# Pairwise-interaction (FM2) term reworked: products over pairs of batch tiles on the Vector engine, summation moved to the Scalar engine

A Trainium2 kernel in raw Bass, reviewed for correctness before it was run.

## The reference

~~~python
import numpy as np
import jax
import jax.numpy as jnp
def _softmax(x, axis=-1):
    return jax.nn.softmax(x, axis=axis)
def _gelu(x):
    return jax.nn.gelu(x, approximate=True)
def _silu(x):
    return jax.nn.silu(x)
def _sigmoid(x):
    return jax.nn.sigmoid(x)
def _layernorm(x, axis=-1, eps=1e-05):
    m = jnp.mean(x, axis=axis, keepdims=True)
    v = jnp.var(x, axis=axis, keepdims=True)
    return (x - m) / jnp.sqrt(v + eps)
def _scatter_add(tgt, idx, src, axis=0):
    return tgt.at[idx].add(src)
def _segment_sum(src, seg, n):
    return jax.ops.segment_sum(src, seg, n)
kernel_name = 'mk_rec_standalone_d1_rec_r8_a0e561'
def setup_inputs(seed: int=0):
    np.random.seed(seed)
    _w = jnp.asarray
    def _rec_inputs():
        import jax
        import jax.numpy as jnp
        _rk = jax.random.key(seed)
        r_X_dense = -0.000171701 + 0.999137 * jax.random.normal(jax.random.fold_in(_rk, 1), (1024, 13), jnp.float32)
        r_X_sparse = jnp.stack([jax.random.randint(jax.random.fold_in(jax.random.fold_in(_rk, 2), 0), (1024,), 1, 1000, jnp.int32), jax.random.randint(jax.random.fold_in(jax.random.fold_in(_rk, 2), 1), (1024,), 0, 7999, jnp.int32), jax.random.randint(jax.random.fold_in(jax.random.fold_in(_rk, 2), 2), (1024,), 7, 7999, jnp.int32), jax.random.randint(jax.random.fold_in(jax.random.fold_in(_rk, 2), 3), (1024,), 2, 7999, jnp.int32), jax.random.randint(jax.random.fold_in(jax.random.fold_in(_rk, 2), 4), (1024,), 1, 1000, jnp.int32), jax.random.randint(jax.random.fold_in(jax.random.fold_in(_rk, 2), 5), (1024,), 4, 1000, jnp.int32), jax.random.randint(jax.random.fold_in(jax.random.fold_in(_rk, 2), 6), (1024,), 2, 7991, jnp.int32), jax.random.randint(jax.random.fold_in(jax.random.fold_in(_rk, 2), 7), (1024,), 1, 7998, jnp.int32), jax.random.randint(jax.random.fold_in(jax.random.fold_in(_rk, 2), 8), (1024,), 4, 7999, jnp.int32), jax.random.randint(jax.random.fold_in(jax.random.fold_in(_rk, 2), 9), (1024,), 0, 1000, jnp.int32), jax.random.randint(jax.random.fold_in(jax.random.fold_in(_rk, 2), 10), (1024,), 2, 999, jnp.int32), jax.random.randint(jax.random.fold_in(jax.random.fold_in(_rk, 2), 11), (1024,), 0, 1000, jnp.int32), jax.random.randint(jax.random.fold_in(jax.random.fold_in(_rk, 2), 12), (1024,), 1, 1000, jnp.int32), jax.random.randint(jax.random.fold_in(jax.random.fold_in(_rk, 2), 13), (1024,), 0, 1000, jnp.int32), jax.random.randint(jax.random.fold_in(jax.random.fold_in(_rk, 2), 14), (1024,), 1, 1000, jnp.int32), jax.random.randint(jax.random.fold_in(jax.random.fold_in(_rk, 2), 15), (1024,), 1, 1000, jnp.int32), jax.random.randint(jax.random.fold_in(jax.random.fold_in(_rk, 2), 16), (1024,), 1, 1000, jnp.int32), jax.random.randint(jax.random.fold_in(jax.random.fold_in(_rk, 2), 17), (1024,), 9, 1000, jnp.int32), jax.random.randint(jax.random.fold_in(jax.random.fold_in(_rk, 2), 18), (1024,), 2, 1000, jnp.int32), jax.random.randint(jax.random.fold_in(jax.random.fold_in(_rk, 2), 19), (1024,), 4, 1000, jnp.int32), jax.random.randint(jax.random.fold_in(jax.random.fold_in(_rk, 2), 20), (1024,), 0, 7999, jnp.int32), jax.random.randint(jax.random.fold_in(jax.random.fold_in(_rk, 2), 21), (1024,), 6, 1000, jnp.int32), jax.random.randint(jax.random.fold_in(jax.random.fold_in(_rk, 2), 22), (1024,), 0, 1000, jnp.int32), jax.random.randint(jax.random.fold_in(jax.random.fold_in(_rk, 2), 23), (1024,), 2, 7997, jnp.int32), jax.random.randint(jax.random.fold_in(jax.random.fold_in(_rk, 2), 24), (1024,), 3, 7999, jnp.int32), jax.random.randint(jax.random.fold_in(jax.random.fold_in(_rk, 2), 25), (1024,), 0, 7997, jnp.int32)], axis=1)
        return (r_X_dense, r_X_sparse)
    r_X_dense, r_X_sparse = _rec_inputs()
    def _L0_rec_setup():
        import jax, jax.numpy as jnp
        import numpy as np
        F = 26
        V_FIELD = 1000
        V = F * V_FIELD
        D_EMB = 16
        DNN_IN = F * F * D_EMB
        H1, H2 = (256, 128)
        BS = 512
        NUM_DENSE = 13
        EPS = 1e-05
        def _bn(x, g, b):
            m = jnp.mean(x, axis=0)
            v = jnp.var(x, axis=0)
            return (x - m) * jax.lax.rsqrt(v + EPS) * g + b
        key = jax.random.key(seed)
        ks = jax.random.split(key, 16)
        def n(k, shape, s=0.05):
            return jax.random.normal(k, shape, dtype=jnp.float32) * s
        return {'X_sparse': jax.random.randint(ks[0], (BS, F), 0, V_FIELD, dtype=jnp.int32), 'X_dense': jax.random.normal(ks[1], (BS, NUM_DENSE), dtype=jnp.float32), 'fm1_emb': n(ks[2], (V, 1)), 'bias': jnp.zeros((1,), jnp.float32), 'fm1_dense_W': n(ks[3], (1, NUM_DENSE)), 'fm1_dense_b': jnp.zeros((1,), jnp.float32), 'emb_tables': n(ks[4], (F, V, D_EMB)), 'dense_W': n(ks[5], (DNN_IN, NUM_DENSE)), 'dense_b': jnp.zeros((DNN_IN,), jnp.float32), 'W1': n(ks[6], (H1, DNN_IN)), 'b1': jnp.zeros((H1,), jnp.float32), 'g1': jnp.ones((H1,), jnp.float32), 'beta1': jnp.zeros((H1,), jnp.float32), 'W2': n(ks[7], (H2, H1)), 'b2': jnp.zeros((H2,), jnp.float32), 'g2': jnp.ones((H2,), jnp.float32), 'beta2': jnp.zeros((H2,), jnp.float32), 'Wout': n(ks[8], (1, H2)), 'bout': jnp.zeros((1,), jnp.float32)}
    _L0_rec_all = _L0_rec_setup()
    _L0_rec_in = {k: v for k, v in _L0_rec_all.items() if k in ('fm1_emb', 'bias', 'fm1_dense_W', 'fm1_dense_b', 'emb_tables', 'dense_W', 'dense_b', 'W1', 'b1', 'g1', 'beta1', 'W2', 'b2', 'g2', 'beta2', 'Wout', 'bout')}
    del _L0_rec_all
    return {'r_X_dense': r_X_dense, 'r_X_sparse': r_X_sparse, 'L0_rec_fm1_emb': _L0_rec_in['fm1_emb'], 'L0_rec_bias': _L0_rec_in['bias'], 'L0_rec_fm1_dense_W': _L0_rec_in['fm1_dense_W'], 'L0_rec_fm1_dense_b': _L0_rec_in['fm1_dense_b'], 'L0_rec_emb_tables': _L0_rec_in['emb_tables'], 'L0_rec_dense_W': _L0_rec_in['dense_W'], 'L0_rec_dense_b': _L0_rec_in['dense_b'], 'L0_rec_W1': _L0_rec_in['W1'], 'L0_rec_b1': _L0_rec_in['b1'], 'L0_rec_g1': _L0_rec_in['g1'], 'L0_rec_beta1': _L0_rec_in['beta1'], 'L0_rec_W2': _L0_rec_in['W2'], 'L0_rec_b2': _L0_rec_in['b2'], 'L0_rec_g2': _L0_rec_in['g2'], 'L0_rec_beta2': _L0_rec_in['beta2'], 'L0_rec_Wout': _L0_rec_in['Wout'], 'L0_rec_bout': _L0_rec_in['bout']}
def reference(r_X_dense, r_X_sparse, L0_rec_fm1_emb, L0_rec_bias, L0_rec_fm1_dense_W, L0_rec_fm1_dense_b, L0_rec_emb_tables, L0_rec_dense_W, L0_rec_dense_b, L0_rec_W1, L0_rec_b1, L0_rec_g1, L0_rec_beta1, L0_rec_W2, L0_rec_b2, L0_rec_g2, L0_rec_beta2, L0_rec_Wout, L0_rec_bout):
    import jax
    import jax.numpy as jnp
    def _L0_rec_ref(X_sparse, X_dense, fm1_emb, bias, fm1_dense_W, fm1_dense_b, emb_tables, dense_W, dense_b, W1, b1, g1, beta1, W2, b2, g2, beta2, Wout, bout):
        import jax, jax.numpy as jnp
        import numpy as np
        F = 26
        V_FIELD = 1000
        V = F * V_FIELD
        D_EMB = 16
        DNN_IN = F * F * D_EMB
        H1, H2 = (256, 128)
        BS = 512
        NUM_DENSE = 13
        EPS = 1e-05
        def _bn(x, g, b):
            m = jnp.mean(x, axis=0)
            v = jnp.var(x, axis=0)
            return (x - m) * jax.lax.rsqrt(v + EPS) * g + b
        offsets = (jnp.arange(F, dtype=X_sparse.dtype) * V_FIELD)[None, :]
        X = X_sparse + offsets
        fm1 = jnp.sum(fm1_emb[X], axis=1) + bias
        fm1 = fm1 + X_dense @ fm1_dense_W.T + fm1_dense_b
        E = emb_tables[:, X, :]
        A = jnp.transpose(E, (1, 0, 2, 3))
        P = A * jnp.swapaxes(A, 1, 2)
        mask = jnp.triu(jnp.ones((F, F), jnp.float32), 1)
        fm2 = jnp.einsum('bijd,ij->b', P, mask)[:, None]
        dnn = A.reshape(A.shape[0], DNN_IN)
        dnn = dnn + jax.nn.relu(X_dense @ dense_W.T + dense_b)
        h = jax.nn.relu(_bn(dnn @ W1.T + b1, g1, beta1))
        h = jax.nn.relu(_bn(h @ W2.T + b2, g2, beta2))
        out = h @ Wout.T + bout
        return jax.nn.sigmoid(fm1 + fm2 + out)
    y = _L0_rec_ref(r_X_sparse, r_X_dense, L0_rec_fm1_emb, L0_rec_bias, L0_rec_fm1_dense_W, L0_rec_fm1_dense_b, L0_rec_emb_tables, L0_rec_dense_W, L0_rec_dense_b, L0_rec_W1, L0_rec_b1, L0_rec_g1, L0_rec_beta1, L0_rec_W2, L0_rec_b2, L0_rec_g2, L0_rec_beta2, L0_rec_Wout, L0_rec_bout)
    return y
_drawn_inputs = setup_inputs
def setup_inputs(seed=0):
    import zlib
    import numpy as np
    out = dict(_drawn_inputs(seed))
    spreads = {'L0_rec_dense_b': (0.0, 0.1),
     'L0_rec_b1': (0.0, 0.8),
     'L0_rec_g1': (1.0, 0.2),
     'L0_rec_beta1': (0.0, 0.588),
     'L0_rec_b2': (0.0, 0.8),
     'L0_rec_g2': (1.0, 0.581),
     'L0_rec_beta2': (0.0, 0.669)}
    factors = {}
    for name, (base, spread) in spreads.items():
        noise = np.random.default_rng([zlib.crc32(name.encode()), seed]).standard_normal(out[name].shape)
        drawn = base * np.exp(spread * noise) if base else spread * noise
        out[name] = jnp.asarray(drawn.astype(out[name].dtype))
    for name, factor in factors.items():
        out[name] = (out[name] * factor).astype(out[name].dtype)
    return out
~~~

## The kernel before

This version passed the check below.

~~~python
import concourse.bass as bass
from concourse import mybir
from contextlib import ExitStack
P = 128
B = 1024
NBT = B // P
HALF = NBT // 2
HB = B // 2
F = 26
V = F * 1000
D_EMB = 16
ROW = F * D_EMB
TROW = ROW + 1
K1 = F * ROW
H1, H2 = 256, 128
NHT = H1 // P
NDENSE = 13
DR = NDENSE + 1
EPS = 1e-5
NKT = -(-K1 // P)
NU = 2 * NKT
PARTS = 3
SPLIT_K = PARTS * PARTS * DR
FM1_COL = K1
DW = K1 + 8
DXP = 8
D_FIRST = 8 * P
D1C = (DW - D_FIRST) // DXP
D_MORE = 8 * P
SQ = F // 2
SPLITS = (("d", 0, 2 * P), ("x", 0, HB), ("x", HB, B), ("d", 2 * P, D_FIRST))
REST_REM = (-3, 0)
REST_PART = (-2, 0)
NA, NX, NXT, NWRAW, NW = 3, 4, 4, 4, 4
KPC = 2
NCH = -(-NKT // KPC)
R_AHEAD, T_AHEAD = 4, 2
W_AHEAD = 10
PIECES = 37
H1_ACT, H1_DVE = ((0, 0), (0, 1), (1, 1)), ((1, 0),)
C_B1, C_G1, C_BETA1, C_B2, C_G2, C_BETA2, C_WOUT, C_BIAS, C_BOUT = 0, 2, 4, 6, 7, 8, 9, 10, 11
C_MASK, NPAR = 12, 16
def segments(kt):
    k, end, out = kt * P, min((kt + 1) * P, K1), []
    while k < end:
        f, c = divmod(k, ROW)
        n = min(end - k, ROW - c)
        out.append((f, c, k - kt * P, n))
        k += n
    return out
def width(kt):
    return min(P, K1 - kt * P)
def first_unit(f):
    return 2 * (f * ROW // P)
def last_unit(f):
    return 2 * (((f + 1) * ROW - 1) // P) + 1
def fm2_rows(v):
    out = []
    for f in range(1, F):
        a = first_unit(f)
        b = first_unit(f + 1) if f + 1 < F else NU
        if a <= v < b:
            n = b - a
            out += [(f, t) for t in range(NBT * (v - a) // n, NBT * (v - a + 1) // n)]
    return out
def fm2_count(f, t):
    return (f - 1) * NBT + t + 1
def keeps_at(v):
    out = []
    if v in (3, 4):
        out.append((0, v - 3))
    for f, t in fm2_rows(v - 1):
        if t % HALF == HALF - 1:
            out.append((f, t // HALF))
    return out
def recommender(nc, table, w1t, x0, d0, d1, xs, params, w2t, parts, out):
    f32, f32r, bf16, i32 = mybir.dt.float32, mybir.dt.float32r, mybir.dt.bfloat16, mybir.dt.int32
    ALU = mybir.AluOpType
    ACT = mybir.ActivationFunctionType
    AX = mybir.AxisListType
    ctx = ExitStack()
    with ctx:
        def sb(name, shape, dt):
            return ctx.enter_context(nc.sbuf_tensor(name, shape, dt))
        def pb(name, shape, dt):
            return ctx.enter_context(nc.psum_tensor(name, shape, dt))
        def sem(name):
            return ctx.enter_context(nc.semaphore(name))
        gath = sb("gath", [P, NA, NBT, TROW], f32)
        kept = sb("kept", [P, NBT, SQ, SQ, D_EMB], f32)
        x = sb("x", [P, NX, HALF, P], f32)
        xhi = sb("xhi", [P, NXT, HB], f32r)
        xlo = sb("xlo", [P, NXT, HB], f32r)
        wraw = sb("wraw", [P, NWRAW, KPC * H1], f32)
        whi = sb("whi", [P, NW, KPC * H1], f32r)
        wlo = sb("wlo", [P, NW, KPC * H1], f32r)
        dense = sb("dense", [P, DW], bf16)
        xd = sb("xd", [P, B], bf16)
        prod = sb("prod", [P, 2, SQ * D_EMB], f32)
        fm2 = sb("fm2", [P, NBT, PIECES], f32)
        fm1 = sb("fm1", [P, F, NBT], f32)
        idx = sb("idx", [P, F, NBT], i32)
        par = sb("par", [P, NPAR], f32)
        w2 = sb("w2", [P, NHT, H2], f32)
        ident = sb("ident", [P, P], f32)
        stats = sb("stats", [P, NHT + 1, 2, 6], f32)
        mv = sb("mv", [P, NHT + 1, 2], f32)
        bn = sb("bn", [P, 8, NHT + 1], f32)
        fin = sb("fin", [P, 6, NBT], f32)
        warm = sb("warm", [P, 3], f32)
        kept_flat = kept[:].rearrange("p a b c d -> p (a b c d)")
        def room(at, n):
            return kept_flat[:, at:at + n]
        raw = {"x": room(0, B), "d": room(1024, D_FIRST)}
        rem = {"x": room(2048, B), "d": room(3072, D_FIRST)}
        head = {"x": room(4096, B // 2).bitcast(bf16), "d": room(4608, D_FIRST // 2).bitcast(bf16)}
        mid = {"x": room(5120, B // 2).bitcast(bf16), "d": room(5632, D_FIRST // 2).bitcast(bf16)}
        part = dense[:, D_FIRST:D_FIRST + PARTS * D1C].rearrange("p (j c) -> p j c", j=PARTS)
        left_at = D_FIRST + (PARTS + 1) * D1C // 2 * 2
        left = dense[:, left_at:left_at + 2 * D1C].bitcast(f32)
        xi = room(14336, F * NBT).bitcast(i32)
        of = room(14592, F * NBT).bitcast(i32)
        xf = room(14848, F * NBT)
        neg = room(15104, F * NBT)
        h1 = room(0, NHT * B).rearrange("p (t b) -> p t b", t=NHT)
        h2 = room(2048, B)
        acc = [[pb(f"acc{t}{g}", [P, HB], f32) for g in range(2)] for t in range(NHT)]
        rps = [pb(f"rps{i}", [P, HALF, P], f32) for i in range(2)]
        tps = [pb(f"tps{i}", [P, HB], f32) for i in range(2)]
        x0_in, d0_in, d1_in, xs_in, par_in, par2_in = (
            sem(n) for n in ("x0_in", "d0_in", "d1_in", "xs_in", "par_in", "par2_in"))
        idx_ready, offs_ready, part_ready, rest_ready, parts_out = (
            sem(n) for n in ("idx_ready", "offs_ready", "part_ready", "rest_ready", "parts_out"))
        head_done, rem_done, mid_done, split_done = (
            sem(n) for n in ("head_done", "rem_done", "mid_done", "split_done"))
        dense_more_in, dense_rest_in = sem("dense_more_in"), sem("dense_rest_in")
        w_in = [sem(f"w_in{i}") for i in range(NWRAW)]
        gathered = [[sem(f"gathered{i}_{g}") for g in range(2)] for i in range(NA)]
        ident0, ident_ready = sem("ident0"), sem("ident_ready")
        r_done, x_done, t_done, hi_done, lo_done, mm_done = (
            sem(n) for n in ("r_done", "x_done", "t_done", "hi_done", "lo_done", "mm_done"))
        whi_done, wlo_done = sem("whi_done"), sem("wlo_done")
        fm2_done, prod_done, keep_done, fm1_done = sem("fm2_done"), sem("prod_done"), sem("keep_done"), sem("fm1_done")
        step_done, warm_ready, std_done, l2_done, h2_done, logit_done = (
            sem(n) for n in ("step_done", "warm_ready", "std_done", "l2_done", "h2_done", "logit_done"))
        h1_done = [[sem(f"h1_done{t}{g}") for g in range(2)] for t in range(NHT)]
        var_done, norm_done, sum_done, y_done, y_out = (
            sem(n) for n in ("var_done", "norm_done", "sum_done", "y_done", "y_out"))
        block = ctx.enter_context(nc.Block())
        def keep_count(f):
            return 2 * (f + 1)
        @block.sync
        def _(sp):
            sp.dma_start(xi, xs).then_inc(xs_in, 16)
            sp.dma_start(raw["x"][0:SPLIT_K, :], x0).then_inc(x0_in, 16)
            for c in range(NWRAW):
                sp.dma_start(wraw[:, c, :], w1t[c]).then_inc(w_in[c], 16)
            sp.dma_start(w2[:], w2t).then_inc(par2_in, 16)
            def load_w(c):
                sp.wait_ge(wlo_done, c - NWRAW + 1)
                sp.dma_start(wraw[:, c % NWRAW, :], w1t[c]).then_inc(w_in[c % NWRAW], 16)
            load_w(NWRAW)
            sp.wait_ge(part_ready, PARTS)
            sp.dma_start(parts.rearrange("j r g c -> (r g) j c"), part[0:DR * DXP, :, :]).then_inc(parts_out, 16)
            sp.wait_ge(parts_out, 16)
            rows = parts.rearrange("j r g c -> (j r) (g c)")
            for a, b, done in ((0, D_MORE, dense_more_in), (D_MORE, DW - D_FIRST, dense_rest_in)):
                for i in range(PARTS):
                    at = i * PARTS * DR
                    sp.dma_start(dense[at:at + PARTS * DR, D_FIRST + a:D_FIRST + b], rows[:, a:b]).then_inc(done, 16)
                load_w(NWRAW + (1 if a == 0 else 2))
            for c in range(NWRAW + 3, NCH):
                load_w(c)
            sp.wait_ge(y_done, 1)
            sp.dma_start(out, fin[:, 5, :]).then_inc(y_out, 16)
            sp.wait_ge(y_out, 16)
        @block.gpsimd
        def _(pool):
            nc.gpsimd.iota(of, pattern=[[V // F, F], [0, NBT]], base=0, channel_multiplier=0).then_inc(offs_ready, 1)
            nc.gpsimd.memset(ident[:], 0.0).then_inc(ident0, 1)
            pool.wait_ge(ident0, 1)
            nc.gpsimd.affine_select(out=ident[:], in_=ident[:], compare_op=ALU.not_equal, fill=1.0, base=0,
                                    pattern=[[-1, P]], channel_multiplier=1).then_inc(ident_ready, 1)
            chunk = 0
            pool.wait_ge(idx_ready, 1)
            for f in range(F + NA):
                while chunk < NCH and (f >= F or KPC * 2 * chunk <= f * 2 * ROW // P - 5):
                    if chunk >= NW:
                        pool.wait_ge(mm_done, 2 * KPC * (chunk - NW + 1))
                    pool.wait_ge(whi_done, chunk + 1)
                    nc.gpsimd.tensor_tensor(wlo[:, chunk % NW, :], wraw[:, chunk % NWRAW, :],
                                            whi[:, chunk % NW, :].bitcast(f32), ALU.subtract).then_inc(wlo_done, 1)
                    chunk += 1
                if f >= NA:
                    old = f - NA
                    pool.wait_ge(x_done, last_unit(old) + 1)
                    pool.wait_ge(keep_done, keep_count(old))
                    nc.gpsimd.tensor_copy(fm1[:, old, :], gath[:, old % NA, :, ROW]).then_inc(fm1_done, 1)
                if f < F:
                    if f >= NA:
                        pool.wait_ge(fm1_done, f - NA + 1)
                    for t in range(NBT):
                        nc.gpsimd.indirect_dma_start(
                            gath[:, f % NA, t, :], None, table,
                            bass.IndirectOffsetOnAxis(ap=idx[:, f, t:t + 1], axis=0)).then_inc(gathered[f % NA][t // HALF], 16)
        @block.scalar
        def _(act):
            def make_whi(c):
                act.wait_ge(w_in[c % NWRAW], 16 * (c // NWRAW + 1))
                if c >= NW:
                    act.wait_ge(mm_done, 2 * KPC * (c - NW + 1))
                nc.scalar.copy(whi[:, c % NW, :], wraw[:, c % NWRAW, :]).then_inc(whi_done, 1)
            def keep(f, g):
                tiles = slice(g * HALF, (g + 1) * HALF)
                src = gath[:, f % NA, tiles, 0:ROW].rearrange("p b (t d) -> p b t d", d=D_EMB)
                if f >= 1:
                    act.wait_ge(fm2_done, fm2_count(f, g * HALF + HALF - 1))
                if f == 0:
                    act.wait_ge(gathered[0][g], 16 * HALF)
                    act.wait_ge(split_done, len(SPLITS))
                    act.wait_ge(idx_ready, 1)
                if f < SQ:
                    last = nc.scalar.copy(kept[:, tiles, f, :, :], src[:, :, SQ:F, :])
                    if f + 1 < SQ:
                        last = nc.scalar.copy(kept[:, tiles, f + 1:SQ, f, :], src[:, :, f + 1:SQ, :])
                elif f + 1 < F:
                    c = f - SQ
                    last = nc.scalar.copy(kept[:, tiles, c + 1:SQ, c, :], src[:, :, f + 1:F, :])
                else:
                    last = act.nop()
                last.then_inc(keep_done, 1)
            act.dma_start(par[:], params).then_inc(par_in, 16)
            act.dma_start(raw["d"][0:SPLIT_K, :], d0).then_inc(d0_in, 16)
            act.dma_start(left[0:DR * DXP, :], d1).then_inc(d1_in, 16)
            act.wait_ge(warm_ready, 1)
            nc.scalar.activation(warm[:, 1:2], warm[:, 0:1], ACT.Sqrt)
            def split_head(n):
                of_, a, b = SPLITS[n]
                act.wait_ge(x0_in if of_ == "x" else d0_in, 16)
                nc.scalar.copy(head[of_][0:SPLIT_K, a:b], raw[of_][0:SPLIT_K, a:b]).then_inc(head_done, 1)
            def split_mid(n):
                of_, a, b = SPLITS[n]
                act.wait_ge(rem_done, n + 1)
                nc.scalar.copy(mid[of_][0:SPLIT_K, a:b], rem[of_][0:SPLIT_K, a:b]).then_inc(mid_done, 1)
            def rest_part(j):
                if j == 0:
                    act.wait_ge(d1_in, 16)
                else:
                    act.wait_ge(rest_ready, j)
                nc.scalar.copy(part[0:DR * DXP, j, :], left[0:DR * DXP, :]).then_inc(part_ready, 1)
            for n in range(len(SPLITS) + 1):
                if n < len(SPLITS):
                    split_head(n)
                if n >= 1:
                    split_mid(n - 1)
            make_whi(0)
            rest_part(0)
            make_whi(1)
            chunk = 2
            for s in range(-R_AHEAD, NU):
                while chunk < NCH and 2 * KPC * chunk - W_AHEAD <= s:
                    make_whi(chunk)
                    chunk += 1
                u = s + T_AHEAD
                if 0 <= u < NU:
                    w = width(u // 2)
                    act.wait_ge(t_done, u + 1)
                    if u >= NXT:
                        act.wait_ge(mm_done, u - NXT + 1)
                    nc.scalar.copy(xhi[0:w, u % NXT, :], tps[u % 2][0:w, :]).then_inc(hi_done, 1)
                if s in REST_PART:
                    rest_part(1 + REST_PART.index(s))
                for f, g in keeps_at(s + R_AHEAD):
                    keep(f, g)
            act.wait_ge(var_done, 1)
            nc.scalar.activation(bn[:, 1, 0:NHT], bn[:, 0, 0:NHT], ACT.Sqrt).then_inc(std_done, 1)
            act.wait_ge(norm_done, 1)
            act.wait_ge(fm2_done, fm2_count(F - 1, NBT - 1))
            for t, g in H1_ACT:
                nc.scalar.activation(h1[:, t, g * HB:(g + 1) * HB], acc[t][g][:], ACT.Relu, bias=bn[:, 6, t:t + 1],
                                     scale=bn[:, 5, t:t + 1]).then_inc(h1_done[t][g], 1)
            act.wait_ge(var_done, 2)
            nc.scalar.activation(bn[:, 1, NHT:NHT + 1], bn[:, 0, NHT:NHT + 1], ACT.Sqrt).then_inc(std_done, 1)
            nc.scalar.activation(warm[:, 2:3], warm[:, 0:1], ACT.Sigmoid)
            act.wait_ge(norm_done, 2)
            for g in range(2):
                nc.scalar.activation(h2[:, g * HB:(g + 1) * HB], rps[g][:].rearrange("p a b -> p (a b)"), ACT.Relu,
                                     bias=bn[:, 6, NHT:NHT + 1], scale=bn[:, 5, NHT:NHT + 1]).then_inc(h2_done, 1)
            act.wait_ge(sum_done, 1)
            nc.scalar.activation(fin[:, 5, :], fin[:, 4, :], ACT.Sigmoid).then_inc(y_done, 1)
        @block.vector
        def _(dve):
            steps = [0]
            def link(ins):
                steps[0] += 1
                ins.then_inc(step_done, 1)
                dve.wait_ge(step_done, steps[0])
            nc.vector.memset(warm[:, 0:1], 1.0).then_inc(warm_ready, 1)
            def split_rem(n):
                of_, a, b = SPLITS[n]
                m = C_MASK + (0 if of_ == "x" else 2)
                dve.wait_ge(head_done, n + 1)
                nc.vector.scalar_tensor_tensor(
                    out=rem[of_][0:SPLIT_K, a:b], in0=head[of_][0:SPLIT_K, a:b], scalar=par[0:SPLIT_K, m:m + 1],
                    in1=raw[of_][0:SPLIT_K, a:b], op0=ALU.mult, op1=ALU.add).then_inc(rem_done, 1)
            def split_last(n):
                of_, a, b = SPLITS[n]
                m = C_MASK + (1 if of_ == "x" else 3)
                dve.wait_ge(mid_done, n + 1)
                nc.vector.scalar_tensor_tensor(
                    out={"x": xd, "d": dense}[of_][0:SPLIT_K, a:b], in0=mid[of_][0:SPLIT_K, a:b],
                    scalar=par[0:SPLIT_K, m:m + 1], in1=rem[of_][0:SPLIT_K, a:b], op0=ALU.mult,
                    op1=ALU.add).then_inc(split_done, 1)
            def rest_rem(j):
                dve.wait_ge(part_ready, j + 1)
                rows = left[0:DR * DXP, :]
                nc.vector.tensor_tensor(rows, rows, part[0:DR * DXP, j, :], ALU.subtract).then_inc(rest_ready, 1)
            dve.wait_ge(xs_in, 16)
            dve.wait_ge(offs_ready, 1)
            link(nc.vector.tensor_tensor(xf, xi, of, ALU.add))
            link(nc.vector.tensor_scalar(neg, xf, 0.0, float(V), ALU.is_lt, ALU.mult))
            link(nc.vector.tensor_tensor(xf, xf, neg, ALU.add))
            nc.vector.tensor_scalar(idx[:].rearrange("p f t -> p (f t)"), xf, 0.0, float(V - 1), ALU.max,
                                    ALU.min).then_inc(idx_ready, 1)
            dve.wait_ge(par_in, 16)
            for n in range(len(SPLITS) + 1):
                if n < len(SPLITS):
                    split_rem(n)
                if n >= 1:
                    split_last(n - 1)
            products = [0]
            def product(f, t, piece, a, b):
                i = products[0]
                products[0] += 1
                if i >= 2:
                    dve.wait_ge(prod_done, i - 1)
                o = prod[:, i % 2, 0:a.shape[1] * D_EMB].rearrange("p (n d) -> p n d", d=D_EMB)
                nc.vector.scalar_tensor_tensor(out=o, in0=a, scalar=1.0, in1=b, op0=ALU.mult, op1=ALU.mult,
                                               accum_out=fm2[:, t, piece:piece + 1]).then_inc(prod_done, 1)
                return i + 1
            def interact(f, t):
                a = gath[:, f % NA, t, 0:ROW].rearrange("p (t d) -> p t d", d=D_EMB)
                dve.wait_ge(keep_done, keep_count(f - 1) - 1 + t // HALF)
                if f < SQ:
                    product(f, t, f - 1, a[:, 0:f, :], kept[:, t, f, 0:f, :])
                else:
                    c = f - SQ
                    piece = SQ - 1 + (2 * c - 1 if c else 0)
                    product(f, t, piece, a[:, 0:SQ, :], kept[:, t, 0:SQ, c, :])
                    if c:
                        product(f, t, piece + 1, a[:, SQ:f, :], kept[:, t, c, 0:c, :])
                dve.wait_ge(prod_done, products[0])
                dve.sem_inc(fm2_done, 1)
            for s in range(-R_AHEAD, NU):
                if s in REST_REM:
                    rest_rem(REST_REM.index(s))
                u = s + R_AHEAD
                if u < NU:
                    kt, g = divmod(u, 2)
                    dve.wait_ge(r_done, u + 1)
                    if u >= NX:
                        dve.wait_ge(t_done, u - NX + 1)
                    for f, c, o, n in segments(kt):
                        dve.wait_ge(gathered[f % NA][g], 16 * HALF * (f // NA + 1))
                        last = nc.vector.scalar_tensor_tensor(
                            out=x[:, u % NX, :, o:o + n], in0=rps[u % 2][:, :, o:o + n], scalar=0.0,
                            in1=gath[:, f % NA, g * HALF:(g + 1) * HALF, c:c + n], op0=ALU.max, op1=ALU.add)
                    last.then_inc(x_done, 1)
                    for f, t in fm2_rows(u):
                        interact(f, t)
                u = s + T_AHEAD
                if 0 <= u < NU:
                    w = width(u // 2)
                    dve.wait_ge(hi_done, u + 1)
                    nc.vector.tensor_tensor(xlo[0:w, u % NXT, :], tps[u % 2][0:w, :],
                                            xhi[0:w, u % NXT, :].bitcast(f32), ALU.subtract).then_inc(lo_done, 1)
            def normalise(first, n, bias, g, beta):
                c = slice(first, first + n)
                raw_mean, var = mv[:, c, 0], mv[:, c, 1]
                nc.vector.tensor_scalar_add(bn[:, 0, c], var, EPS).then_inc(var_done, 1)
                link(nc.vector.tensor_tensor(bn[:, 2, c], raw_mean, par[:, bias:bias + n], ALU.add))
                link(nc.vector.tensor_tensor(bn[:, 7, c], par[:, bias:bias + n], bn[:, 2, c], ALU.subtract))
                dve.wait_ge(std_done, 1 if first == 0 else 2)
                link(nc.vector.reciprocal(bn[:, 2, c], bn[:, 1, c]))
                nc.vector.tensor_tensor(bn[:, 1, c], bn[:, 2, c], par[:, g:g + n], ALU.mult)
                link(nc.vector.scalar_tensor_tensor(out=bn[:, 3, c], in0=bn[:, 2, c], scalar=-0.5, in1=bn[:, 2, c],
                                                    op0=ALU.mult, op1=ALU.mult))
                link(nc.vector.tensor_tensor(bn[:, 4, c], bn[:, 3, c], bn[:, 0, c], ALU.mult))
                link(nc.vector.scalar_tensor_tensor(out=bn[:, 5, c], in0=bn[:, 4, c], scalar=1.5, in1=bn[:, 1, c],
                                                    op0=ALU.add, op1=ALU.mult))
                link(nc.vector.tensor_tensor(bn[:, 3, c], bn[:, 7, c], bn[:, 5, c], ALU.mult))
                link(nc.vector.tensor_tensor(bn[:, 6, c], bn[:, 3, c], par[:, beta:beta + n], ALU.add))
                dve.sem_inc(norm_done, 1)
            for g in range(2):
                dve.wait_ge(mm_done, NU - 1 + g)
                for t in range(NHT):
                    last = nc.vector.bn_stats(stats[:, t, g, :], acc[t][g][:])
            link(last)
            for t in range(NHT):
                last = nc.vector.bn_aggr(mv[:, t, :], stats[:, t, :, :])
            link(last)
            normalise(0, NHT, C_B1, C_G1, C_BETA1)
            for t, g in H1_DVE:
                o = h1[:, t, g * HB:(g + 1) * HB]
                link(nc.vector.tensor_scalar(o, acc[t][g][:], bn[:, 5, t:t + 1], bn[:, 6, t:t + 1], ALU.mult, ALU.add))
                nc.vector.tensor_scalar_max(o, o, 0.0).then_inc(h1_done[t][g], 1)
            dve.wait_ge(fm1_done, F)
            nc.vector.tensor_reduce(fin[:, 0, :], fm1[:].rearrange("p f t -> p t f"), AX.X, ALU.add)
            link(nc.vector.tensor_reduce(fin[:, 1, :], fm2[:], AX.X, ALU.add))
            link(nc.vector.tensor_tensor(fin[:, 2, :], fin[:, 0, :], fin[:, 1, :], ALU.add))
            link(nc.vector.tensor_scalar(fin[:, 3, :], fin[:, 2, :], par[:, C_BIAS:C_BIAS + 1],
                                         par[:, C_BOUT:C_BOUT + 1], ALU.add, ALU.add))
            for g in range(2):
                dve.wait_ge(l2_done, g + 1)
                last = nc.vector.bn_stats(stats[:, NHT, g, :], rps[g][:].rearrange("p a b -> p (a b)"))
            link(last)
            link(nc.vector.bn_aggr(mv[:, NHT, :], stats[:, NHT, :, :]))
            normalise(NHT, 1, C_B2, C_G2, C_BETA2)
            dve.wait_ge(logit_done, 1)
            nc.vector.tensor_tensor(fin[:, 4, :], tps[0][:, 0:NBT], fin[:, 3, :], ALU.add).then_inc(sum_done, 1)
        @block.tensor
        def _(pe):
            def dense_products(u):
                kt, g = divmod(u, 2)
                w = width(kt)
                if u < 2 * 2 + 1:
                    pe.wait_ge(split_done, (2, 3, 3, 3, 4)[u])
                if kt == D_FIRST // P and g == 0:
                    pe.wait_ge(dense_more_in, 16 * PARTS)
                if kt == (D_FIRST + D_MORE) // P and g == 0:
                    pe.wait_ge(dense_rest_in, 16 * PARTS)
                if u >= 2:
                    pe.wait_ge(x_done, u - 1)
                for q in range(HALF):
                    t = g * HALF + q
                    last = nc.tensor.matmul(rps[u % 2][:, q, 0:w], xd[0:SPLIT_K, t * P:(t + 1) * P],
                                            dense[0:SPLIT_K, kt * P:kt * P + w], start=True, stop=True)
                last.then_inc(r_done, 1)
            def transposes(u):
                w = width(u // 2)
                pe.wait_ge(x_done, u + 1)
                if u >= 2:
                    pe.wait_ge(lo_done, u - 1)
                for q in range(HALF):
                    last = nc.tensor.transpose(tps[u % 2][0:w, q * P:(q + 1) * P], x[:, u % NX, q, 0:w], ident[:])
                last.then_inc(t_done, 1)
            def layer1(u):
                kt, g = divmod(u, 2)
                w = width(kt)
                c = kt // KPC
                if u % (2 * KPC) == 0:
                    pe.wait_ge(wlo_done, c + 1)
                pe.wait_ge(lo_done, u + 1)
                for t in range(NHT):
                    col = kt % KPC * H1 + t * P
                    hi, lo = whi[0:w, c % NW, col:col + P], wlo[0:w, c % NW, col:col + P]
                    nc.tensor.matmul(acc[t][g][:], hi, xhi[0:w, u % NXT, :], start=(kt == 0), stop=False)
                    nc.tensor.matmul(acc[t][g][:], hi, xlo[0:w, u % NXT, :], start=False, stop=False)
                    last = nc.tensor.matmul(acc[t][g][:], lo, xhi[0:w, u % NXT, :], start=False,
                                            stop=(kt == NKT - 1))
                last.then_inc(mm_done, 1)
            pe.wait_ge(ident_ready, 1)
            for s in range(-R_AHEAD, NU):
                if s + R_AHEAD < NU:
                    dense_products(s + R_AHEAD)
                if 0 <= s + T_AHEAD < NU:
                    transposes(s + T_AHEAD)
                if s >= 0:
                    layer1(s)
            pe.wait_ge(par_in, 16)
            pe.wait_ge(par2_in, 16)
            for g in range(2):
                for t in range(NHT):
                    pe.wait_ge(h1_done[t][g], 1)
                    last = nc.tensor.matmul(rps[g][:].rearrange("p a b -> p (a b)"), w2[:, t, :],
                                            h1[:, t, g * HB:(g + 1) * HB], start=(t == 0), stop=(t == NHT - 1))
                last.then_inc(l2_done, 1)
            for t in range(NBT):
                nc.tensor.matmul(tps[0][:, t:t + 1], xd[0:SPLIT_K, t * P:(t + 1) * P],
                                 dense[0:SPLIT_K, FM1_COL:FM1_COL + 1], start=True, stop=False)
                pe.wait_ge(h2_done, t // HALF + 1)
                last = nc.tensor.matmul(tps[0][:, t:t + 1], h2[:, t * P:(t + 1) * P], par[:, C_WOUT:C_WOUT + 1],
                                        start=False, stop=True)
            last.then_inc(logit_done, 1)
def kernel(r_X_dense, r_X_sparse, L0_rec_fm1_emb, L0_rec_bias, L0_rec_fm1_dense_W, L0_rec_fm1_dense_b,
           L0_rec_emb_tables, L0_rec_dense_W, L0_rec_dense_b, L0_rec_W1, L0_rec_b1, L0_rec_g1, L0_rec_beta1,
           L0_rec_W2, L0_rec_b2, L0_rec_g2, L0_rec_beta2, L0_rec_Wout, L0_rec_bout):
    import numpy as np
    import concourse.bacc as bacc
    from concourse.bass_utils import run_bass_kernel_spmd
    def a(v):
        return np.asarray(v)
    def by_field(v):
        v = a(v)
        return v.reshape(F, F, D_EMB, -1).transpose(1, 0, 2, 3).reshape(K1, -1)
    table = np.concatenate([a(L0_rec_emb_tables).transpose(1, 0, 2).reshape(V, ROW), a(L0_rec_fm1_emb)], axis=1)
    w1 = np.zeros((NCH * KPC * P, H1), np.float32)
    w1[:K1] = by_field(a(L0_rec_W1).T)
    w1 = w1.reshape(NCH, KPC, P, H1).transpose(0, 2, 1, 3).reshape(NCH, P, KPC * H1)
    dw = np.zeros((DR, DW), np.float32)
    dw[:NDENSE, :K1] = by_field(L0_rec_dense_W).T
    dw[NDENSE, :K1] = by_field(L0_rec_dense_b)[:, 0]
    dw[:NDENSE, FM1_COL] = a(L0_rec_fm1_dense_W)[0]
    dw[NDENSE, FM1_COL] = a(L0_rec_fm1_dense_b)[0]
    dx = np.ones((DR, B), np.float32)
    dx[:NDENSE] = a(r_X_dense).reshape(P, NBT, NDENSE).transpose(2, 1, 0).reshape(NDENSE, B)
    x0 = np.tile(dx, (PARTS * PARTS, 1))
    d0 = np.tile(dw[:, :D_FIRST], (PARTS * PARTS, 1))
    d1 = dw[:, D_FIRST:].reshape(DR * DXP, D1C)
    xs = a(r_X_sparse).reshape(P, NBT, F).transpose(0, 2, 1).reshape(P, F * NBT)
    params = np.zeros((P, NPAR), np.float32)
    params[:, C_B1:C_B1 + NHT] = a(L0_rec_b1).reshape(NHT, P).T
    params[:, C_G1:C_G1 + NHT] = a(L0_rec_g1).reshape(NHT, P).T
    params[:, C_BETA1:C_BETA1 + NHT] = a(L0_rec_beta1).reshape(NHT, P).T
    params[:, C_B2], params[:, C_G2], params[:, C_BETA2] = a(L0_rec_b2), a(L0_rec_g2), a(L0_rec_beta2)
    params[:, C_WOUT] = a(L0_rec_Wout)[0]
    params[:, C_BIAS] = a(L0_rec_bias)[0]
    params[:, C_BOUT] = a(L0_rec_bout)[0]
    row = np.arange(SPLIT_K)
    for c, p in ((C_MASK, row // (PARTS * DR)), (C_MASK + 2, row // DR % PARTS)):
        params[:SPLIT_K, c] = np.where(p >= 1, -1.0, 0.0)
        params[:SPLIT_K, c + 1] = np.where(p >= 2, -1.0, 0.0)
    w2 = a(L0_rec_W2).T.reshape(NHT, P, H2).transpose(1, 0, 2)
    nc = bacc.Bacc("TRN2", target_bir_lowering=False, num_devices=1)
    arrays, args = {}, []
    for name, v in (("table", table), ("w1t", w1), ("x0", x0), ("d0", d0), ("d1", d1), ("xs", xs), ("params", params), ("w2t", w2)):
        arrays[name] = np.ascontiguousarray(v)
        args.append(nc.dram_tensor(name, v.shape, mybir.dt.from_np(v.dtype), kind="ExternalInput").ap())
    parts = nc.dram_tensor("parts", (PARTS, DR, DXP, D1C), mybir.dt.bfloat16, kind="Internal").ap()
    out = nc.dram_tensor("y", (P, NBT), mybir.dt.float32, kind="ExternalOutput").ap()
    recommender(nc, *args, parts, out)
    r = run_bass_kernel_spmd(nc, [arrays], core_ids=[0])
    return np.asarray(r.results[0]["y"]).reshape(B, 1)
~~~

## The change

The second-order term was computed on the Vector engine one batch tile at a time, with a fused multiply and accumulator output and a wait on its own result after every tile. The new version multiplies two batch tiles per step with plain `tensor_tensor` into a two-slot `prod` buffer. The Scalar engine then sums each row with a Copy activation and `accum_out`. This shortens the Vector engine's instruction stream, gives the reduction to another engine, and leaves one `fm2` column per field instead of 37 pieces.

~~~diff
--- before.py
+++ after.py
@@ -4,8 +4,9 @@
 P = 128
 B = 1024
 NBT = B // P
 HALF = NBT // 2
+NPAIR = NBT // 2
 HB = B // 2
 F = 26
 V = F * 1000
 D_EMB = 16
@@ -35,9 +36,8 @@
 KPC = 2
 NCH = -(-NKT // KPC)
 R_AHEAD, T_AHEAD = 4, 2
 W_AHEAD = 10
-PIECES = 37
 H1_ACT, H1_DVE = ((0, 0), (0, 1), (1, 1)), ((1, 0),)
 C_B1, C_G1, C_BETA1, C_B2, C_G2, C_BETA2, C_WOUT, C_BIAS, C_BOUT = 0, 2, 4, 6, 7, 8, 9, 10, 11
 C_MASK, NPAR = 12, 16
 def segments(kt):
@@ -53,26 +53,26 @@
 def first_unit(f):
     return 2 * (f * ROW // P)
 def last_unit(f):
     return 2 * (((f + 1) * ROW - 1) // P) + 1
-def fm2_rows(v):
+def fm2_pairs(v):
     out = []
     for f in range(1, F):
         a = first_unit(f)
         b = first_unit(f + 1) if f + 1 < F else NU
         if a <= v < b:
             n = b - a
-            out += [(f, t) for t in range(NBT * (v - a) // n, NBT * (v - a + 1) // n)]
+            out += [(f, t) for t in range(-(-NPAIR * (v - a) // n), -(-NPAIR * (v - a + 1) // n))]
     return out
-def fm2_count(f, t):
-    return (f - 1) * NBT + t + 1
+def pair_count(f, t):
+    return (f - 1) * NPAIR + t + 1
 def keeps_at(v):
     out = []
     if v in (3, 4):
         out.append((0, v - 3))
-    for f, t in fm2_rows(v - 1):
-        if t % HALF == HALF - 1:
-            out.append((f, t // HALF))
+    for f, t in fm2_pairs(v - 1):
+        if (t + 1) * 2 % HALF == 0:
+            out.append((f, (t + 1) * 2 // HALF - 1))
     return out
 def recommender(nc, table, w1t, x0, d0, d1, xs, params, w2t, parts, out):
     f32, f32r, bf16, i32 = mybir.dt.float32, mybir.dt.float32r, mybir.dt.bfloat16, mybir.dt.int32
     ALU = mybir.AluOpType
@@ -95,10 +95,10 @@
         whi = sb("whi", [P, NW, KPC * H1], f32r)
         wlo = sb("wlo", [P, NW, KPC * H1], f32r)
         dense = sb("dense", [P, DW], bf16)
         xd = sb("xd", [P, B], bf16)
-        prod = sb("prod", [P, 2, SQ * D_EMB], f32)
-        fm2 = sb("fm2", [P, NBT, PIECES], f32)
+        prod = sb("prod", [P, 2, 2, (F - 1) * D_EMB], f32)
+        fm2 = sb("fm2", [P, NBT, F - 1], f32)
         fm1 = sb("fm1", [P, F, NBT], f32)
         idx = sb("idx", [P, F, NBT], i32)
         par = sb("par", [P, NPAR], f32)
         w2 = sb("w2", [P, NHT, H2], f32)
@@ -139,9 +139,9 @@
         ident0, ident_ready = sem("ident0"), sem("ident_ready")
         r_done, x_done, t_done, hi_done, lo_done, mm_done = (
             sem(n) for n in ("r_done", "x_done", "t_done", "hi_done", "lo_done", "mm_done"))
         whi_done, wlo_done = sem("whi_done"), sem("wlo_done")
-        fm2_done, prod_done, keep_done, fm1_done = sem("fm2_done"), sem("prod_done"), sem("keep_done"), sem("fm1_done")
+        prod_done, acc_done, keep_done, fm1_done = sem("prod_done"), sem("acc_done"), sem("keep_done"), sem("fm1_done")
         step_done, warm_ready, std_done, l2_done, h2_done, logit_done = (
             sem(n) for n in ("step_done", "warm_ready", "std_done", "l2_done", "h2_done", "logit_done"))
         h1_done = [[sem(f"h1_done{t}{g}") for g in range(2)] for t in range(NHT)]
         var_done, norm_done, sum_done, y_done, y_out = (
@@ -209,13 +209,19 @@
                 act.wait_ge(w_in[c % NWRAW], 16 * (c // NWRAW + 1))
                 if c >= NW:
                     act.wait_ge(mm_done, 2 * KPC * (c - NW + 1))
                 nc.scalar.copy(whi[:, c % NW, :], wraw[:, c % NWRAW, :]).then_inc(whi_done, 1)
+            def accumulate(f, t):
+                act.wait_ge(prod_done, pair_count(f, t))
+                for i in range(2):
+                    row = prod[:, pair_count(f, t) % 2, i, 0:f * D_EMB]
+                    last = nc.scalar.activation(row, row, ACT.Copy, accum_out=fm2[:, 2 * t + i, f - 1:f])
+                last.then_inc(acc_done, 1)
             def keep(f, g):
                 tiles = slice(g * HALF, (g + 1) * HALF)
                 src = gath[:, f % NA, tiles, 0:ROW].rearrange("p b (t d) -> p b t d", d=D_EMB)
                 if f >= 1:
-                    act.wait_ge(fm2_done, fm2_count(f, g * HALF + HALF - 1))
+                    act.wait_ge(prod_done, pair_count(f, (g + 1) * HALF // 2 - 1))
                 if f == 0:
                     act.wait_ge(gathered[0][g], 16 * HALF)
                     act.wait_ge(split_done, len(SPLITS))
                     act.wait_ge(idx_ready, 1)
@@ -271,12 +277,14 @@
                 if s in REST_PART:
                     rest_part(1 + REST_PART.index(s))
                 for f, g in keeps_at(s + R_AHEAD):
                     keep(f, g)
+                for f, t in fm2_pairs(s + R_AHEAD - 1):
+                    accumulate(f, t)
             act.wait_ge(var_done, 1)
             nc.scalar.activation(bn[:, 1, 0:NHT], bn[:, 0, 0:NHT], ACT.Sqrt).then_inc(std_done, 1)
             act.wait_ge(norm_done, 1)
-            act.wait_ge(fm2_done, fm2_count(F - 1, NBT - 1))
+            act.wait_ge(prod_done, pair_count(F - 1, NPAIR - 1))
             for t, g in H1_ACT:
                 nc.scalar.activation(h1[:, t, g * HB:(g + 1) * HB], acc[t][g][:], ACT.Relu, bias=bn[:, 6, t:t + 1],
                                      scale=bn[:, 5, t:t + 1]).then_inc(h1_done[t][g], 1)
             act.wait_ge(var_done, 2)
@@ -327,31 +335,26 @@
                 if n < len(SPLITS):
                     split_rem(n)
                 if n >= 1:
                     split_last(n - 1)
-            products = [0]
-            def product(f, t, piece, a, b):
-                i = products[0]
-                products[0] += 1
-                if i >= 2:
-                    dve.wait_ge(prod_done, i - 1)
-                o = prod[:, i % 2, 0:a.shape[1] * D_EMB].rearrange("p (n d) -> p n d", d=D_EMB)
-                nc.vector.scalar_tensor_tensor(out=o, in0=a, scalar=1.0, in1=b, op0=ALU.mult, op1=ALU.mult,
-                                               accum_out=fm2[:, t, piece:piece + 1]).then_inc(prod_done, 1)
-                return i + 1
-            def interact(f, t):
-                a = gath[:, f % NA, t, 0:ROW].rearrange("p (t d) -> p t d", d=D_EMB)
-                dve.wait_ge(keep_done, keep_count(f - 1) - 1 + t // HALF)
+            def multiply(f, t):
+                tiles = slice(2 * t, 2 * t + 2)
+                a = gath[:, f % NA, tiles, 0:ROW].rearrange("p b (t d) -> p b t d", d=D_EMB)
+                dve.wait_ge(keep_done, keep_count(f - 1) - 1 + 2 * t // HALF)
+                n = pair_count(f, t)
+                if n > 2:
+                    dve.wait_ge(acc_done, n - 2)
+                o = prod[:, n % 2, :, 0:f * D_EMB].rearrange("p b (t d) -> p b t d", d=D_EMB)
                 if f < SQ:
-                    product(f, t, f - 1, a[:, 0:f, :], kept[:, t, f, 0:f, :])
+                    last = nc.vector.tensor_tensor(o, a[:, :, 0:f, :], kept[:, tiles, f, 0:f, :], ALU.mult)
                 else:
                     c = f - SQ
-                    piece = SQ - 1 + (2 * c - 1 if c else 0)
-                    product(f, t, piece, a[:, 0:SQ, :], kept[:, t, 0:SQ, c, :])
+                    last = nc.vector.tensor_tensor(o[:, :, 0:SQ, :], a[:, :, 0:SQ, :], kept[:, tiles, 0:SQ, c, :],
+                                                   ALU.mult)
                     if c:
-                        product(f, t, piece + 1, a[:, SQ:f, :], kept[:, t, c, 0:c, :])
-                dve.wait_ge(prod_done, products[0])
-                dve.sem_inc(fm2_done, 1)
+                        last = nc.vector.tensor_tensor(o[:, :, SQ:f, :], a[:, :, SQ:f, :],
+                                                       kept[:, tiles, c, 0:c, :], ALU.mult)
+                last.then_inc(prod_done, 1)
             for s in range(-R_AHEAD, NU):
                 if s in REST_REM:
                     rest_rem(REST_REM.index(s))
                 u = s + R_AHEAD
@@ -365,10 +368,10 @@
                         last = nc.vector.scalar_tensor_tensor(
                             out=x[:, u % NX, :, o:o + n], in0=rps[u % 2][:, :, o:o + n], scalar=0.0,
                             in1=gath[:, f % NA, g * HALF:(g + 1) * HALF, c:c + n], op0=ALU.max, op1=ALU.add)
                     last.then_inc(x_done, 1)
-                    for f, t in fm2_rows(u):
-                        interact(f, t)
+                    for f, t in fm2_pairs(u):
+                        multiply(f, t)
                 u = s + T_AHEAD
                 if 0 <= u < NU:
                     w = width(u // 2)
                     dve.wait_ge(hi_done, u + 1)
@@ -404,8 +407,9 @@
                 o = h1[:, t, g * HB:(g + 1) * HB]
                 link(nc.vector.tensor_scalar(o, acc[t][g][:], bn[:, 5, t:t + 1], bn[:, 6, t:t + 1], ALU.mult, ALU.add))
                 nc.vector.tensor_scalar_max(o, o, 0.0).then_inc(h1_done[t][g], 1)
             dve.wait_ge(fm1_done, F)
+            dve.wait_ge(acc_done, pair_count(F - 1, NPAIR - 1))
             nc.vector.tensor_reduce(fin[:, 0, :], fm1[:].rearrange("p f t -> p t f"), AX.X, ALU.add)
             link(nc.vector.tensor_reduce(fin[:, 1, :], fm2[:], AX.X, ALU.add))
             link(nc.vector.tensor_tensor(fin[:, 2, :], fin[:, 0, :], fin[:, 1, :], ALU.add))
             link(nc.vector.tensor_scalar(fin[:, 3, :], fin[:, 2, :], par[:, C_BIAS:C_BIAS + 1],
~~~

## The check

The check is the build for the chip, then a run in the instruction-level simulator with its race detector on. The run must end, and the outputs must be finite and agree with the reference within bounds. The ways it can end:

A. it passes
B. a data race: two accesses to the same memory (SBUF, PSUM or DRAM) that nothing orders, a PSUM bank conflict among them
C. a semaphore race: a wait that different increments can meet, or an increment or clear that is not ordered with a wait and can change what the wait sees
D. deadlock or hang: instructions wait on each other for ever, whether the build finds the cycle, the simulator stops, or the run times out
E. NaN or inf turns up in an output or on the way
F. wrong values: finite, but they differ from the reference by more than the check allows
G. a read of memory that was never written or still holds another tile's data, or an access out of bounds
H. the build refuses the kernel: no space, an operand or instruction that the hardware rules do not allow, or a check of the builder such as low-precision accumulation
I. the chip stops the program with an error

## The review, before the run

**Schedule.** `first_unit(f)` is 2·floor(3.25f), so a field spans 6 or 8 units.
- The ceilings in `fm2_pairs` telescope from 0 to 4. With 6 units the pairs fall at offsets 0, 1, 3, 4; with 8 at 0, 2, 4, 6. Each pair occurs once, and no unit holds two.
- Both engines use the same order, so `pair_count` runs 1 to 100 without gaps.
- Pairs 0 and 1 lie in half 0, pairs 2 and 3 in half 1. The x step has waited on the matching `gathered[f % NA][g]` by offset 0 or 1, before each pair reads `gath`.

**`prod`.** The Vector engine writes slot `n % 2` and Scalar reads and rewrites it in place.
- Read after write: `act.wait_ge(prod_done, pair_count(f, t))`.
- Reuse: `dve.wait_ge(acc_done, n - 2)`, which names the previous user of that slot; n = 1 and 2 are first uses.
- Only the second activation, and only the second `tensor_tensor` for `c > 0`, increments. `keep` already relies on the same in-order completion.

**`kept`.** `keep(f, g)` overwrites cells that `multiply(f, ·)` reads. It now waits for `pair_count(f, (g + 1) * HALF // 2 - 1)`, which is pair 1 or pair 3, the last reader of that half. In the other direction, `keep_count(f - 1) - 1 + 2 * t // HALF` gives 2f−1 for pairs 0 and 1 and 2f for pairs 2 and 3, as before.

**`gath`.** With `NA` = 3 the slot is refilled after `x_done` and `keep_done`. `keep_done` follows `prod_done`, so the unsignalled Vector reads are covered.

**`h1` over `kept`.** Scalar waits for `prod_done` 100. The Vector engine's own write comes after several `link` waits on later instructions of its own. `multiply(25, 2)` waited for `keep_done` 50, which orders the last `kept` write.

**Deadlock.** This is the new loop between engines.
- Vector trip s handles unit v = s+4 and needs the sum of pair n−2, at unit v' < v, done in Scalar trip v'−3 ≤ s.
- That Scalar trip needs Vector multiplies only through trip v'−4 < s, transposes of units up to s+2, and `lo_done` from trips already finished.
- The Scalar trip that waits for pair 0 of f needs the gather of f. Before that gather, Pool handles only chunks with 4·chunk ≤ 6.5f−5, whose `make_whi` ran at trip 6.5f−15 or earlier.
- Keeps come earlier than before, so Pool is not held longer. No cycle appears.
- The last pair is at unit 168 and is summed at s = 165, inside the loop.

**Semaphores.** `prod_done` and `acc_done` each have one incrementing engine and end at 100. The `nop` increments for f = 25 still follow the last real keep through the `hi_done` chain into `prod_done`. The final reduce waits for `acc_done` 100.

**Initialisation and values.** `fm2` is [8][25], and every (2t+i, f−1) is written. `prod` rows are read only over `0:f * D_EMB`, all just written. The operand pairing is unchanged, with `kept[.., 0:SQ, c]` and `kept[.., c, 0:c]`. Sums stay fp32.

**Operand rules.** The widest operand, `kept[:, tiles, 0:SQ, c, :]`, has three free dims. The Trainium skill's page on DVE scalar operands describes the two-tensor layout as three 3-D patterns, and partitions are encoded separately, so it fits. All inputs start at partition 0. Copy with immediate bias and scale needs no extra operand, and the ScalarE activation tables page allows the accumulator output with any table.

**Space.** `prod` grows from 1664 to 6400 bytes per partition and `fm2` shrinks from 1184 to 800. The total is about 210,340 bytes. The SBUF page gives about 208 KiB, leaving about 2.5 KB.

The least trusted place is `nc.scalar.activation(row, row, ACT.Copy, accum_out=...)`. It is the first Scalar accumulator output in this kernel, done in place, and the narrow SBUF margin stands beside it. Nothing shown forbids either.

Chances: A 86%, B 4%, C 1%, D 2%, E 1%, F 2%, G 1%, H 3%, I 0%.

Forecast: A.

## The result

The version passed the check.

## Why

The run passed with the race detector on, so the orders below were enough there. No run with a part left out is shown. The version before also passed, which vouches for the unchanged `kept` layout and gathers but not for the new handover.

**`prod` slots.** Pair n uses slot `n % 2`.
- Scalar starts after `act.wait_ge(prod_done, pair_count(f, t))`, and Vector reuses the slot after `dve.wait_ge(acc_done, n - 2)`. Pair n−2 is the slot's previous user, so write, in-place read and rewrite form one chain.
- A wait for n−3 would not name the slot's previous user. The order would then rest on Vector's `hi_done` wait of the trip before, whose Scalar copy is issued after the sums of pair n−2 (not run).

**One increment per pair.** `multiply` issues one or two `tensor_tensor` instructions and ends with a single `last.then_inc(prod_done, 1)`. `accumulate` issues two activations and one `acc_done`. Both counts reach 25·4 = 100.
- One increment per instruction in `multiply` would have added 4 for each of the 12 fields with `c > 0`, and later waits would have been met early (not run).

**`kept`.** For f ≥ 1, `keep(f, g)` waits for pair 1 or pair 3 of field f, that field's last reader of its half. `multiply` waits for `keep_done` 2f−1 (pairs 0, 1) or 2f (pairs 2, 3), the count that `keep(f-1, g)` completes.
- The `nop` for field 25 could complete that count only if it ran before `keep(24, 1)` ended. It waits for pair (25, 1), at unit 162 + 2 = 164, so Vector trip 160.
- Before that, Vector passed the `hi_done` wait of trip 159. Scalar's copy for it comes after `keep(24, 1)`, issued at trip 157 (pair at unit 156 + 4 = 160, less 3).

**Progress.** Pairs sit at offsets 0, 1, 3, 4 or 0, 2, 4, 6, so pair n−2 lies at least 3 units back. Its sum is in Scalar trip v'−3 ≤ (v−3)−3 = s−2, where Vector is in trip s = v−4. The slot wait therefore always looks at a Scalar trip at least two behind, and of the Vector engine's work that trip needs only earlier trips.

**`fm2`.** The array shrank to `[P, NBT, F - 1]`, and `2 * t + i` with `f - 1` writes all 8·25 cells. Keeping 37 columns would have let the `tensor_reduce` read cells never written (not run). That reduce follows `dve.wait_ge(acc_done, pair_count(F - 1, NPAIR - 1))`.

**Values.** Each `fm2` cell must hold one row's sum, so each activation has to start its own sum. Agreement with the reference shows that the simulator does this.

The evidence does not settle whether the change is faster, nor how near the values come to the bound.

## On a chip

The pass leaves open whether the chip restarts the Scalar accumulator for each in-place `Copy` with `accum_out`, and whether one increment on the second of two instructions also covers the first one's write; the code relies on both. It also leaves open whether moving the sums to the Scalar engine saves time; nothing shown measures that.

## The review in hindsight

The forecast was right. The deciding steps were the slot chain, "`dve.wait_ge(acc_done, n - 2)`, which names the previous user of that slot", and the check that one increment per pair takes both semaphores to 100. The `nop` increments for field 25 were also followed to a real ordering chain rather than waved through.

Two places were thinner than they look. For the distance between the two pairs, the progress argument used only v' < v. Counting the offsets gives a distance of at least 3 units, which makes the room for the Scalar engine plain.

The review named the `accum_out` activation as least trusted, but closed it with the operand and table rules alone. Whether each activation starts a new sum was not asked, although two run back to back in `accumulate` and both write `fm2` cells that are added up later. The run answered it for the simulator.

## What to carry to other kernels

When a reduction moves from one engine to another, write down for each buffer slot the wait before reading and the wait before reuse, and check that the reuse wait names that slot's previous user. If a step may issue one or two instructions, count the increments each step really issues, see that the totals match the last wait, and ask what makes an increment on the last instruction cover the earlier one's write. When a result array is resized, check that every cell the final reduce reads is written.
